# A change to a kernel

A Trainium2 kernel in Tile for eight cores. Each change is traced through the code before it is run; then its result is given, and at the end why.

## The inputs

From the reference program:

~~~python
kernel_name = 'mk_xattn_ffn_d1_seqx_r8_f5a9f1'
~~~

The reference program's inputs, by name, type and shape, before any split over the cores:

~~~text
x: bfloat16 [16, 256, 128]
ctx_1024: bfloat16 [16, 64, 128]
L0_xattn_Wk: bfloat16 [128, 128]
L0_xattn_Wv: bfloat16 [128, 128]
L0_xattn_bv: bfloat16 [128]
L0_xattn_Wq: bfloat16 [128, 128]
L0_xattn_bq: bfloat16 [128]
L0_xattn_Wo: bfloat16 [128, 128]
L0_xattn_bo: bfloat16 [128]
L0_ffn_Wr: bfloat16 [128, 8]
L0_ffn_br: bfloat16 [8]
L0_ffn_W1: bfloat16 [8, 128, 512]
L0_ffn_b1: bfloat16 [8, 512]
L0_ffn_g1: bfloat16 [8, 512]
L0_ffn_be1: bfloat16 [8, 512]
L0_ffn_W2: bfloat16 [8, 512, 128]
L0_ffn_b2: bfloat16 [8, 128]
L0_ffn_g2: bfloat16 [8, 128]
L0_ffn_be2: bfloat16 [8, 128]
~~~

## The kernel

This version passes the check below.

~~~python
import ml_dtypes
import numpy as np
from concourse import mybir
from concourse.libnrt import (
    PhysicalAddress,
    get_dma_mask_from_physical,
    logical_to_physical_core_id,
)
BF = mybir.dt.bfloat16
F16 = mybir.dt.float16
F32 = mybir.dt.float32
U32 = mybir.dt.uint32
AF = mybir.ActivationFunctionType
ALU = mybir.AluOpType
AX = mybir.AxisListType
ET = mybir.EngineType
EPS = 1e-5
CHIP = ("core_a", "core_b", "hbm")
def input_shard_spec():
    return {"x": (CHIP, None, None), "ctx_1024": (CHIP, None, None)}
def _route(arm, src_rank, dst_rank):
    base = arm.logical - arm.logical % 8
    s = logical_to_physical_core_id(base + src_rank, arm.node_id_4, trn_type="TRN2")
    d = logical_to_physical_core_id(base + dst_rank, arm.node_id_4, trn_type="TRN2")
    return PhysicalAddress.from_phys(d, node_id=arm.node_id_4), get_dma_mask_from_physical(s, d)
def kernel(tc, ins, outs):
    nc = tc.nc
    pe, act, dve, pool, sp = nc.tensor, nc.scalar, nc.vector, nc.gpsimd, nc.sync
    W = {k: ins["L0_ffn_" + k] for k in ("Wr", "br", "W1", "b1", "g1", "be1", "W2", "b2", "g2", "be2")}
    A = {k: ins["L0_xattn_" + k] for k in ("Wk", "Wv", "bv", "Wq", "bq", "Wo", "bo")}
    blob = np.zeros((128, 128 * 3 + 12 + 512), np.float32)
    eye = np.eye(128, dtype=np.float32)
    blob[:, 0:128] = eye
    blob[:, 128:256] = eye
    blob[127, 128:256] = -1.0
    blob[:, 255] = 0.0
    blob[0, 256 + 127] = 1.0
    for j in range(4):
        blob[j, 384 + j] = 1.0
        blob[j, 388 + j] = -1.0
        blob[4 + j, 388 + j] = 1.0
        blob[j, 396 + 128 * j:524 + 128 * j] = 1.0
    cdram = nc.inline_tensor(blob.astype(ml_dtypes.bfloat16), name="consts_bf")
    sb_cm = tc.sbuf_pool(name="sb", bufs=1)
    wk_cm = tc.sbuf_pool(name="wk", bufs=2)
    ps_cm = tc.psum_pool(name="ps", bufs=1)
    with sb_cm as sb, wk_cm as wk, ps_cm as ps:
        def T(shape, dt, name):
            return sb.tile(shape, dt, name=name)
        def PS(tag, shape, dt, name):
            return ps.tile(shape, dt, name=name, tag=tag, bufs={"z": 3, "h": 2, "a": 1, "s": 1, "m": 1}[tag])
        C = T([128, 908], BF, "C")
        IB = C[:, 0:128]
        X = T([128, 2, 2, 128], BF, "X")
        CTX = T([128, 128], BF, "CTX")
        WK, WQ, WV, WO = (T([128, 128], BF, n) for n in ("WK", "WQ", "WV", "WO"))
        W1 = T([128, 8, 512], BF, "W1")
        W2 = T([128, 8, 4, 128], BF, "W2")
        W1p = T([128, 8, 512], BF, "W1p")
        W2p = T([128, 8, 4, 128], BF, "W2p")
        GBR = T([16, 512], BF, "GBR")
        BQ = T([128, 2], BF, "BQ")
        BO = T([1, 128], BF, "BO")
        BR = T([1, 8], BF, "BR")
        WR = T([128, 8], BF, "WR")
        G2R = T([8, 128], BF, "G2R")
        FR = T([12, 2, 128], BF, "FR")
        B2R = T([8, 2, 128], BF, "B2R")
        ones = T([128, 128], BF, "ones")
        dve.memset(ones[:], 1.0)
        junk = T([128, 512], BF, "junk")
        dve.memset(junk[:], 0.0)
        IH = T([128, 128], F16, "IH")
        sp.dma_start(out=X[:], in_=ins["x"][:, :, :].rearrange("b (p a) d -> p b a d", a=2))
        act.dma_start(out=WQ[:], in_=A["Wq"][:, :])
        sp.dma_start(out=C[:, 0:396], in_=cdram[:, 0:396])
        act.dma_start(out=WK[:], in_=A["Wk"][:, :])
        act.preload_act_table_set("natural_log_exp_and_others")
        sp.dma_start(out=CTX[:], in_=ins["ctx_1024"][:, :, :].rearrange("b c d -> (b c) d"))
        sp.dma_start(out=WO[:], in_=A["Wo"][:, :])
        sp.dma_start(out=WV[:], in_=A["Wv"][:, :])
        pool.dma_start(out=BQ[:, 0:1], in_=A["bq"][:].rearrange("(p o) -> p o", o=1))
        pool.dma_start(out=BO[:], in_=A["bo"][:].rearrange("(o p) -> o p", o=1))
        pool.dma_start(out=BQ[:, 1:2], in_=A["bv"][:].rearrange("(p o) -> p o", o=1))
        pool.dma_start(out=GBR[0:8, :], in_=W["g1"][:, :])
        pool.dma_start(out=GBR[8:16, :], in_=W["be1"][:, :])
        pool.dma_start(out=W1p[127:128, :, :], in_=W["b1"][:, :].rearrange("(o e) f -> o e f", o=1))
        for e in range(0, 8, 2):
            sp.dma_start(out=W1[:, e:e + 2, :], in_=W["W1"][e:e + 2, :, :].rearrange("e d f -> d e f"))
            if e == 2:
                sp.dma_start(out=W2[:, 0:2], in_=W["W2"][0:2, :, :].rearrange("e (f c) d -> f e c d", c=4))
        for e in range(2, 8, 2):
            sp.dma_start(out=W2[:, e:e + 2], in_=W["W2"][e:e + 2, :, :].rearrange("e (f c) d -> f e c d", c=4))
        pool.dma_start(out=WR[:], in_=W["Wr"][:, :])
        pool.dma_start(out=BR[:], in_=W["br"][:].rearrange("(o p) -> o p", o=1))
        pool.memset(B2R[:], 0.0)
        pool.dma_start(out=C[0:12, 396:908], in_=cdram[0:12, 396:908])
        pool.memset(FR[:], 0.0)
        pool.dma_start(out=B2R[4:8], in_=W["b2"][:, :].rearrange("(g j) d -> j g d", g=2))
        pool.dma_start(out=G2R[:], in_=W["g2"][:, :])
        pool.dma_start(out=FR[4:8], in_=W["g2"][:, :].rearrange("(g j) d -> j g d", g=2))
        pool.dma_start(out=FR[8:12], in_=W["be2"][:, :].rearrange("(g j) d -> j g d", g=2))
        iota = T([128, 8], F32, "iota")
        pool.iota(iota[:], pattern=[[1, 8]], base=0, channel_multiplier=0, allow_small_or_imprecise_dtypes=True)
        eps1 = T([128, 1], F32, "eps1")
        dve.memset(eps1[:], EPS)
        xaT = T([128, 2, 256], F16, "xaT")
        dve.memset(xaT[:], 1.0)
        xnT = T([128, 4, 128], F16, "xnT")
        dve.memset(xnT[:], 1.0)
        VO = T([128, 2, 2, 128], F16, "VO")
        dve.memset(VO[:], 0.0)
        O512 = T([128, 32], BF, "O512")
        dve.memset(O512[:], 1.0 / 512)
        O128 = T([128, 32], BF, "O128")
        dve.memset(O128[:], 1.0 / 128)
        ONEH = T([1, 128], F16, "ONEH")
        dve.memset(ONEH[:], 1.0)
        jp = PS("z", [128, 512], F32, "jp")
        def warm(n, w=512):
            for _ in range(n):
                pe.matmul(jp[:, 0:w], lhsT=junk[:, 0:128], rhs=junk[:, 0:w], start=True, stop=True)
        XA = T([128, 4, 128], F16, "XA")
        XN = T([128, 4, 128], F16, "XN")
        st1 = T([128, 4, 6], F32, "st1")
        mv1 = T([128, 4, 2], F32, "mv1")
        lv1 = T([128, 4], F32, "lv1")
        rs1 = T([128, 4], F32, "rs1")
        P = T([128, 2, 2, 64], F16, "P")
        psm = T([128, 4], F32, "psm")
        nmx = T([128, 4], F32, "nmx")
        rinv = T([128, 4], F32, "rinv")
        PT = T([128, 2, 128], F16, "PT")
        X2 = T([128, 4, 128], F32, "X2")
        st2 = T([128, 4, 6], F32, "st2")
        mv2 = T([128, 4, 2], F32, "mv2")
        lv2s = T([128, 4], F32, "lv2s")
        rs2 = T([128, 4], F32, "rs2")
        def bn(b, src, st):
            for a in range(2):
                dve.bn_stats(st[:, 2 * b + a, :], src(2 * b + a))
        def ag(b, st, mv):
            for i in (2 * b, 2 * b + 1):
                dve.bn_aggr(mv[:, i, :], st[:, i, :])
        def rstd(b, mv, lv, rs):
            r = slice(2 * b, 2 * b + 2)
            act.activation(lv[:, r], mv[:, r, 1], AF.Ln, bias=eps1[:, 0:1])
            act.activation(rs[:, r], lv[:, r], AF.Exp, scale=-0.5)
        def norm(b, out, src, mv, rs):
            for i in (2 * b, 2 * b + 1):
                dve.tensor_scalar(out[:, i, :], src(i), mv[:, i, 0:1], rs[:, i:i + 1], op0=ALU.subtract, op1=ALU.mult)
        def turn(b, src, dst):
            tp = PS("h", [128, 2, 128], F16, "tp")
            for a in range(2):
                pe.transpose(tp[:, a, :], src[:, 2 * b + a, :], IH[:])
            return lambda: act.copy(dst, tp[0:127, :, :])
        xs = lambda i: X[:, i // 2, i % 2, :]
        x2s = lambda i: X2[:, i, :]
        W1P = {}
        def prep_w1(e, tag="z"):
            w1_p = PS(tag, [128, 512], F32, "w1_p")
            pe.matmul(w1_p[:], lhsT=C[:, 128:256], rhs=W1[:, e, :], start=True, stop=True)
            return lambda: act.copy(W1p[0:127, e, :], w1_p[0:127, :])
        GB = T([128, 8, 4, 2], BF, "GB")
        def prep_gb():
            gb_p = PS("m", [128, 4, 16], BF, "gb_p")
            for c in range(4):
                pe.transpose(gb_p[:, c, :], GBR[:, c::4], IB[0:16, 0:16])
            dve.tensor_copy(GB[:].rearrange("p e c s -> p c s e"), gb_p[:].rearrange("p c (s e) -> p c s e", s=2))
        def prep_w2(e):
            pool.tensor_tensor(W2p[:, e], W2[:, e], GB[:, e, :, 0:1].broadcast_to([128, 4, 128]), op=ALU.mult)
        CDB = T([8, 2, 4, 128], BF, "CDB")
        MK = T([8, 4], F32, "MK")
        CDP, CDRP = {}, {}
        def rows_a(g):
            if g == 0:
                CDP[0] = PS("a", [128, 2, 4, 2], F32, "cd_p")
            for j in range(4):
                for c in range(4):
                    pe.matmul(CDP[0][:, g, j, :], lhsT=W2[:, 4 * g + j, c, :], rhs=GB[:, 4 * g + j, c, :], start=c == 0, stop=c == 3)
        def rows_b():
            CDc = T([128, 2, 2, 4], BF, "CDc")
            dve.tensor_copy(CDc[:].rearrange("p g s j -> p g j s"), CDP[0][:])
            CDP[1] = CDc
        def rows_c():
            CDRP[0] = PS("a", [8, 2, 128], BF, "cdr_p")
            for g in range(2):
                pe.transpose(CDRP[0][:, g, :], CDP[1][:, g].rearrange("p s j -> p (s j)"), IB)
        CDR = T([8, 2, 128], BF, "CDR")
        def rows_d():
            dve.tensor_tensor(CDR[:], CDRP[0][:], B2R[:], op=ALU.add)
        def rows_e(j):
            act.activation(CDB[:, :, j, :], CDR[:], AF.Copy, scale=MK[:, j:j + 1])
        G2T = T([128, 8], F32, "G2T")
        DG = T([128, 8, 128], BF, "DG")
        def prep_g2t():
            g2_p = PS("a", [128, 8], BF, "g2_p")
            pe.transpose(g2_p[:], G2R[:], IB[0:8, 0:8])
            dve.tensor_copy(G2T[:], g2_p[:])
        def prep_dg(e):
            pool.tensor_scalar(DG[:, e, :], IB, G2T[:, e:e + 1], None, op0=ALU.mult)
        WRp = T([128, 8], F16, "WRp")
        def prep_wr():
            wr_p = PS("m", [128, 8], F32, "wr_p")
            pe.matmul(wr_p[:], lhsT=C[:, 128:256], rhs=WR[:], start=True, stop=False)
            pe.matmul(wr_p[:], lhsT=C[0:1, 256:384], rhs=BR[0:1, :], start=False, stop=True)
            dve.tensor_copy(WRp[:], wr_p[:])
        LG = T([128, 4, 8], F32, "LG")
        mx8 = T([128, 4, 8], F32, "mx8")
        ix8 = T([128, 4, 8], U32, "ix8")
        ixf = T([128, 4, 2], F32, "ixf")
        dl = T([128, 4], F32, "dl")
        ex = T([128, 4], F32, "ex")
        gk = T([128, 4, 2], F32, "gk")
        exq = T([128, 4], F32, "exq")
        geq = T([128, 4, 2, 8], F32, "geq")
        gate = T([128, 4, 8], F32, "gate")
        CM = T([128, 2, 2, 2, 12], BF, "CM")
        gte = T([128, 4, 2, 8], F32, "gte")
        def router(part):
            if part == 0:
                lg_p = PS("m", [128, 4, 8], F32, "lg_p")
                for i in range(4):
                    pe.matmul(lg_p[:, i, :], lhsT=xnT[:, i, :], rhs=WRp[:], start=True, stop=True)
                dve.tensor_copy(LG[:], lg_p[:])
            elif part == 1:
                for i in range(4):
                    dve.max(mx8[:, i, :], LG[:, i, :])
                for i in range(4):
                    dve.max_index(ix8[:, i, :], mx8[:, i, :], LG[:, i, :])
                dve.tensor_tensor(dl[:], mx8[:, :, 1], mx8[:, :, 0], op=ALU.subtract)
                dve.tensor_copy(ixf[:], ix8[:, :, 0:2])
                act.activation(ex[:], dl[:], AF.Exp)
            elif part == 2:
                dve.tensor_tensor(geq[:], iota[:].rearrange("p (a k e) -> p a k e", a=1, k=1).broadcast_to([128, 4, 2, 8]), ixf[:].rearrange("p a (k e) -> p a k e", e=1).broadcast_to([128, 4, 2, 8]), op=ALU.is_equal)
                dve.tensor_scalar(exq[:], ex[:], 1.0, None, op0=ALU.add)
            elif part == 3:
                dve.reciprocal(gk[:, :, 0], exq[:])
            elif part == 4:
                dve.tensor_tensor(gk[:, :, 1], gk[:, :, 0], ex[:], op=ALU.mult)
            elif part == 5:
                dve.tensor_tensor(gte[:], geq[:], gk[:].rearrange("p a (k e) -> p a k e", e=1).broadcast_to([128, 4, 2, 8]), op=ALU.mult)
            elif part == 6:
                dve.tensor_tensor(gate[:], gte[:, :, 0, :], gte[:, :, 1, :], op=ALU.add)
            else:
                for g in range(2):
                    dve.tensor_copy(CM[:, :, g, :, 8:12], gate[:, :, 4 * g:4 * g + 4].rearrange("p (b a) e -> p b a e", b=2))
        OUT = T([128, 2, 2, 128], BF, "OUT")
        RCV = T([128, 7, 2, 256], BF, "RCV")
        H, HQ, Z, ST, ACC, WW, WWQ, VEE, R1, R2, S2, MSB, PR, GC = ({} for _ in range(14))
        def mm1(i, hc):
            b, e = i // 8, i % 8
            xr = xnT[:, 2 * b:2 * b + 2, :].rearrange("p a t -> p (a t)")
            if hc == 0:
                H[i] = wk.tile([128, 4, 256], BF, name="H", bufs=4)
                HQ[i] = wk.tile([128, 4, 256], BF, name="HQ", bufs=4)
            hp = PS("h", [128, 2, 256], F32, "hp")
            for k in range(2):
                pe.matmul(hp[:, k, :], lhsT=W1p[:, e, 2 * hc + k::4], rhs=xr, start=True, stop=True)
            act.activation(H[i][:, 2 * hc:2 * hc + 2, :], hp[:], AF.Relu)
        def sq(i, hc):
            hs = slice(2 * hc, 2 * hc + 2)
            eng = pool if hc == 0 and i >= 9 and i < 15 else dve
            eng.tensor_tensor(HQ[i][:, hs, :], H[i][:, hs, :], H[i][:, hs, :], op=ALU.mult)
        def mm2(i):
            g, j, e = i // 4, i % 4, i % 8
            if j % 2 == 0:
                Z[g, j // 2] = PS("z", [128, 2, 256], F32, "zt")
            z = Z[g, j // 2]
            for c in range(4):
                pe.matmul(z[:, j % 2, :], lhsT=W2p[:, e, c, :], rhs=H[i][:, c, :], start=c == 0 and j % 2 == 0, stop=False)
        def stat(i):
            g, j = i // 4, i % 4
            if j == 0:
                ST[g] = PS("s", [128, 2, 2, 4, 32], F32, "st")
            for s, src in ((0, H[i]), (1, HQ[i])):
                for t in range(2):
                    for c in ((0, 1, 2, 3) if s == 0 else (2, 3, 0, 1)):
                        pe.matmul(ST[g][:, t, s, j, :], lhsT=src[:, c, 128 * t:128 * t + 128], rhs=O512[:], start=c == (0, 2)[s], stop=c == (3, 1)[s])
        def s1a(g):
            st = ST[g][:, :, :, :, 0]
            MSB[g] = wk.tile([128, 2, 8], BF, name="MSb")
            msq = wk.tile([128, 2, 4], F32, name="msq")
            ve = wk.tile([128, 2, 4], F32, name="ve")
            lv = wk.tile([128, 2, 4], F32, name="lv")
            VEE[g] = wk.tile([128, 2, 4], F32, name="vee")
            m = wk.tile([128, 2, 4], F32, name="m")
            dve.tensor_copy(m[:], st[:, :, 0, :])
            dve.tensor_tensor(msq[:], m[:], m[:], op=ALU.mult)
            dve.scalar_tensor_tensor(ve[:], st[:, :, 1, :], EPS, msq[:], op0=ALU.add, op1=ALU.subtract)
            dve.tensor_scalar(ve[:], ve[:], EPS, None, op0=ALU.max)
            S1[g] = m, ve, lv
        S1 = {}
        def s1c(g):
            m, ve, lv = S1[g]
            act.activation(lv[:], ve[:], AF.Ln)
            act.activation(MSB[g][:, :, 4:8], lv[:], AF.Exp, scale=0.5)
            dve.tensor_copy(MSB[g][:, :, 0:4], m[:])
            dve.tensor_scalar(VEE[g][:], ve[:], EPS, None, op0=ALU.mult)
        def s1b(g):
            r1_p = PS("m", [8, 2, 128], BF, "r1_p")
            for t in range(2):
                pe.transpose(r1_p[:, t, :], MSB[g][:, t, :], IB)
            R1[g] = wk.tile([8, 256], BF, name="R1")
            dve.tensor_copy(R1[g][:], r1_p[:].rearrange("p t d -> p (t d)"))
        def s2u(g, k):
            for j in (2 * k, 2 * k + 1):
                pe.matmul(Z[g, k][:, j % 2, :], lhsT=CDB[:, g % 2, j, :], rhs=R1[g][:], start=False, stop=j % 2 == 1)
        def s2a(g, k, e1=act, e2=dve):
            if k == 0:
                WW[g] = wk.tile([128, 4, 256], BF, name="WW")
                WWQ[g] = wk.tile([128, 4, 256], BF, name="WWQ")
            ks = slice(2 * k, 2 * k + 2)
            if e1 is act:
                act.activation(WW[g][:, ks, :], Z[g, k][:], AF.Relu)
            else:
                dve.tensor_scalar(WW[g][:, ks, :], Z[g, k][:], 0.0, None, op0=ALU.max)
            if e2 is act:
                act.activation(WWQ[g][:, ks, :], WW[g][:, ks, :], AF.Square)
            else:
                e2.tensor_tensor(WWQ[g][:, ks, :], WW[g][:, ks, :], WW[g][:, ks, :], op=ALU.mult)
        def s2b(g):
            S2[g] = PS("m", [128, 2, 2, 4, 32], F32, "s2")
            for j in range(4):
                for s, src in ((0, WW[g]), (1, WWQ[g])):
                    for t in range(2):
                        pe.matmul(S2[g][:, t, s, j, :], lhsT=src[:, j, 128 * t:128 * t + 128], rhs=O128[:], start=True, stop=True)
        LV2, MU2 = {}, {}
        def s2c(g):
            s2 = S2[g][:, :, :, :, 0]
            msq2 = wk.tile([128, 2, 4], F32, name="msq2")
            v2 = wk.tile([128, 2, 4], F32, name="v2")
            LV2[g] = wk.tile([128, 2, 4], F32, name="lv2")
            MU2[g] = wk.tile([128, 2, 4], F32, name="mu2")
            dve.tensor_copy(MU2[g][:], s2[:, :, 0, :])
            dve.tensor_tensor(msq2[:], MU2[g][:], MU2[g][:], op=ALU.mult)
            dve.tensor_tensor(v2[:], s2[:, :, 1, :], msq2[:], op=ALU.subtract)
            dve.scalar_tensor_tensor(v2[:], v2[:], 0.0, VEE[g][:], op0=ALU.max, op1=ALU.add)
            V2[g] = v2
        V2 = {}
        def s2l(g):
            act.activation(LV2[g][:], V2[g][:], AF.Ln)
            act.activation(LV2[g][:], LV2[g][:], AF.Exp, scale=-0.5)
        def s2d(g):
            b, gg = g // 2, g % 2
            cm = CM[:, b, gg]
            gsl = gate[:, 2 * b:2 * b + 2, 4 * gg:4 * gg + 4]
            dve.tensor_tensor(cm[:, :, 0:4], LV2[g][:], gsl, op=ALU.mult)
            dve.scalar_tensor_tensor(cm[:, :, 4:8], cm[:, :, 0:4], -1.0, MU2[g][:], op0=ALU.mult, op1=ALU.mult)
        def s2e(g):
            r2_p = PS("m", [12, 2, 128], BF, "r2_p")
            for t in range(2):
                pe.transpose(r2_p[:, t, :], CM[:, g // 2, g % 2, t, :], IB)
            R2[g] = wk.tile([12, 256], BF, name="R2")
            dve.tensor_copy(R2[g][:], r2_p[:].rearrange("p t d -> p (t d)"))
        def s3a(g, k, tag="m"):
            if k == 0:
                PR[g] = wk.tile([128, 4, 256], BF, name="PR")
            gc = PS(tag, [128, 2, 256], F32, "gc")
            for kk in range(2):
                pe.matmul(gc[:, kk, :], lhsT=C[0:12, 396 + 128 * (2 * k + kk):524 + 128 * (2 * k + kk)], rhs=R2[g][:], start=True, stop=True)
            ks = slice(2 * k, 2 * k + 2)
            dve.tensor_tensor(PR[g][:, ks, :], gc[:], WW[g][:, ks, :], op=ALU.mult)
        def s3b(g, k):
            gg, b = g % 2, g // 2
            if k == 0:
                if gg == 0:
                    ACC[b] = PS("a", [128, 2, 128], F32, "acc")
                for t in range(2):
                    pe.matmul(ACC[b][:, t, :], lhsT=R2[g][:, 128 * t:128 * t + 128], rhs=FR[:, gg, :], start=gg == 0 and t == 0, stop=False)
            for t in range(2):
                for j in (2 * k, 2 * k + 1):
                    pe.matmul(ACC[b][:, t, :], lhsT=PR[g][:, j, 128 * t:128 * t + 128], rhs=DG[:, 4 * gg + j, :], start=False, stop=gg == 1 and j == 3 and t == 1)
            if gg == 1 and k == 1:
                dve.tensor_tensor(OUT[:, b], ACC[b][:], X2[:, 2 * b:2 * b + 2, :], op=ALU.add)
        def nmax(b, t_p):
            dve.tensor_reduce(nmx[:, 2 * b:2 * b + 2], t_p[:], axis=AX.X, op=ALU.max, negate=True)
        def expo(b, t_p):
            for a in range(2):
                i = 2 * b + a
                act.activation(P[:, b, a, :], t_p[:, a, :], AF.Exp, bias=nmx[:, i:i + 1], accum_out=psm[:, i:i + 1])
        def scores(b, tag):
            t_p = PS(tag, [128, 2, 64], F32, "t_p")
            for a in range(2):
                pe.matmul(t_p[:, a, :], lhsT=xaT[:, b, 128 * a:128 * a + 128], rhs=MQ[:, 64 * b:64 * b + 64], start=True, stop=True)
            return t_p
        def ptrans(b):
            pt_p = PS("h", [128, 128], F16, "pt_p")
            pe.transpose(pt_p[:], P[:, b].rearrange("p a k -> p (a k)"), IH[:])
            dve.tensor_copy(PT[:, b, :], pt_p[:])
            dve.reciprocal(rinv[:, 2 * b:2 * b + 2], psm[:, 2 * b:2 * b + 2])
        def attend(b):
            o_p = PS("s", [128, 2, 128], F32, "o_p")
            pe.matmul(o_p[:], lhsT=PT[:, b, :], rhs=VO[:, b], start=True, stop=True)
            for a in range(2):
                i = 2 * b + a
                dve.scalar_tensor_tensor(X2[:, i, :], o_p[:, a, :], rinv[:, i:i + 1], X[:, b, a, :], op0=ALU.mult, op1=ALU.add)
        with tc.manual_schedule(engines={ET.PE, ET.Activation, ET.DVE, ET.Pool}):
            warm(6)
            bn(0, xs, st1)
            ag(0, st1, mv1)
            rstd(0, mv1, lv1, rs1)
            WQC = T([128, 128], F16, "WQC")
            dve.tensor_tensor(WQC[:, 0:127], WQ[:, 0:127], WQ[:, 127:128].broadcast_to([128, 127]), op=ALU.subtract)
            dve.bn_stats(st1[:, 2, :], X[:, 1, 0, :])
            dve.tensor_copy(IH[:], IB)
            dve.tensor_copy(WQC[:, 127:128], BQ[:, 0:1])
            norm(0, XA, xs, mv1, rs1)
            gt_p = PS("m", [128, 128], F32, "gt_p")
            pe.matmul(gt_p[:], lhsT=WK[:], rhs=WQC[:], start=True, stop=True)
            cT_p = PS("a", [128, 128], BF, "cT_p")
            pe.transpose(cT_p[:], CTX[:], IB)
            wo_p = PS("s", [128, 128], BF, "wo_p")
            pe.transpose(wo_p[:], WO[:], IB)
            GT = T([128, 128], F16, "GT")
            act.mul(GT[:], gt_p[:], float(1.0 / np.sqrt(128.0)))
            cdup = T([128, 2, 2, 64], BF, "cdup")
            act.copy(cdup[:], cT_p[:].rearrange("p (b o k) -> p b o k", b=2, o=1).broadcast_to([128, 2, 2, 64]))
            woT = T([128, 128], BF, "woT")
            dve.tensor_copy(woT[:], wo_p[:])
            x0 = turn(0, XA, xaT[0:127, 0, :].rearrange("p (a t) -> p a t", a=2))
            x0()
            m_p = PS("m", [128, 128], F32, "m_p")
            pe.matmul(m_p[:], lhsT=GT[:], rhs=cdup[:, :, 0, :], start=True, stop=True)
            dve.bn_stats(st1[:, 3, :], X[:, 1, 1, :])
            MQ = T([128, 128], F16, "MQ")
            dve.tensor_copy(MQ[:], m_p[:])
            hv_p = PS("h", [128, 128], F32, "hv_p")
            pe.matmul(hv_p[:], lhsT=WV[:], rhs=woT[:], start=True, stop=True)
            HV = T([128, 128], F16, "HV")
            act.copy(HV[:], hv_p[:])
            ag(1, st1, mv1)
            t0 = scores(0, "s")
            nmax(0, t0)
            rstd(1, mv1, lv1, rs1)
            vo_p = PS("a", [128, 2, 128], F32, "vo_p")
            for b in range(2):
                pe.matmul(vo_p[:, b, :], lhsT=cdup[:, b].rearrange("p a k -> p (a k)"), rhs=HV[:], start=True, stop=False)
                pe.matmul(vo_p[:, b, :], lhsT=ones[0:1, :], rhs=BO[0:1, :], start=False, stop=False)
                pe.matmul(vo_p[:, b, :], lhsT=BQ[:, 1:2].broadcast_to([128, 128]), rhs=woT[:], start=False, stop=True)
            expo(0, t0)
            norm(1, XA, xs, mv1, rs1)
            dve.tensor_copy(VO[0:64, :, 0, :], vo_p[0:64, :, :])
            dve.tensor_copy(VO[64:128, :, 1, :], vo_p[64:128, :, :])
            ptrans(0)
            w0 = prep_w1(0)
            w0()
            attend(0)
            x1 = turn(1, XA, xaT[0:127, 1, :].rearrange("p (a t) -> p a t", a=2))
            x1()
            w1 = prep_w1(1)
            w1()
            bn(0, x2s, st2)
            ag(0, st2, mv2)
            rstd(0, mv2, lv2s, rs2)
            dve.tensor_copy(MK[:], C[0:8, 388:392])
            w2 = prep_w1(2)
            prep_gb()
            w2()
            t1 = scores(1, "m")
            norm(0, XN, x2s, mv2, rs2)
            warm(1)
            nmax(1, t1)
            n0 = turn(0, XN, xnT[0:127, 0:2, :])
            n0()
            prep_w2(0)
            prep_w2(1)
            w3 = prep_w1(3, "a")
            for i in range(17):
                q, r = i // 4, i % 4
                if q >= 1 and r == 1:
                    s1a(q - 1)
                if i < 16:
                    mm1(i, 0)
                    sq(i, 0)
                    mm1(i, 1)
                if i == 0:
                    w3()
                    expo(1, t1)
                if i == 1:
                    ptrans(1)
                if 1 <= i < 5:
                    prep_w1(3 + i, "a")()
                if i == 2:
                    bn(1, x2s, st2)
                    ag(1, st2, mv2)
                    rstd(1, mv2, lv2s, rs2)
                    prep_wr()
                if i == 3:
                    n1 = turn(1, XN, xnT[0:127, 2:4, :])
                    n1()
                if 2 <= i < 8:
                    prep_w2(i)
                if i == 3:
                    prep_g2t()
                if i == 7:
                    for e in range(8):
                        prep_dg(e)
                if i == 4:
                    router(0)
                if i == 5:
                    router(1)
                if q >= 1 and r == 1:
                    s1c(q - 1)
                if q >= 2 and r == 1:
                    s3a(q - 2, 1)
                if q >= 1 and r == 3:
                    s2b(q - 1)
                    s2c(q - 1)
                    s2l(q - 1)
                if i == 6:
                    router(2)
                    router(3)
                if i < 16:
                    sq(i, 1)
                if i == 1:
                    attend(1)
                if i == 2:
                    norm(1, XN, x2s, mv2, rs2)
                if i == 6:
                    for part in (4, 5, 6, 7):
                        router(part)
                if i == 16:
                    s2e(2)
                    mm2(15)
                    stat(15)
                    s3a(2, 0)
                    break
                if i >= 1:
                    mm2(i - 1)
                if q >= 1 and r == 2:
                    s2u(q - 1, 0)
                    s2a(q - 1, 0)
                    s2u(q - 1, 1)
                    s2a(q - 1, 1)
                if q >= 2 and r == 0:
                    s2e(q - 2)
                if q >= 2 and r == 1:
                    s3b(q - 2, 0)
                if i == 5:
                    rows_c()
                    rows_d()
                    for j in range(4):
                        rows_e(j)
                if i >= 1:
                    stat(i - 1)
                if q >= 2 and r == 0:
                    s3a(q - 2, 0)
                if q >= 2 and r == 1:
                    s3b(q - 2, 1)
                if i == 4:
                    rows_a(0)
                    rows_a(1)
                    rows_b()
                if q >= 1 and r == 1:
                    s1b(q - 1)
                if q >= 1 and r == 3:
                    s2d(q - 1)
            s1a(3)
            s1c(3)
            s3b(2, 0)
            s1b(3)
            s3a(2, 1)
            s2u(3, 0)
            s2u(3, 1)
            s2a(3, 0, act, dve)
            s2a(3, 1, dve, act)
            s3b(2, 1)
            s2b(3)
            s2c(3)
            s2l(3)
            s2d(3)
            s2e(3)
            s3a(3, 0)
            s3a(3, 1, "h")
            s3b(3, 0)
            s3b(3, 1)
        o = outs[0][:, :, :].rearrange("(r b) (p a) d -> p r b (a d)", b=2, a=2)
        n_in = None
        with tc.collective(replica_groups=[list(range(8))], shared_outs=[RCV[:]], sems=1) as cc:
            (recv,) = cc.sems
            for arm in tc.SwitchCoreId([ET.Pool, ET.SP], n=256):
                rank = arm.logical % 8
                if rank:
                    pa, mask = _route(arm, rank, 0)
                    cc.remote_dma(RCV[:, rank - 1], OUT[:].rearrange("p b a d -> p b (a d)"), remote_sem=recv, pid=pa.pnc, routing_id=pa.rid, dma_engine_mask=mask)
                else:
                    total = sum(_route(arm, r, 0)[1].bit_count() for r in range(1, 8))
                    cc.wait_entry_barrier(synchronizes=[RCV[:]])
                    cc.wait_inc(recv, total, acquire=[RCV[:]])
                    sp.dma_start(out=o[:, 0], in_=OUT[:].rearrange("p b a d -> p b (a d)"))
                    sp.dma_start(out=o[:, 1:8], in_=RCV[:])
~~~

## The check

Each version is built for the chip and then run in the instruction-level simulator with its race detector on. The run must end, and the outputs must be finite and agree with the reference within bounds. A version can fail by a data race, a semaphore race, a deadlock, NaN or inf, wrong values, a read of memory that it has not written, or a refusal by the build. The simulator fills memory that was never written with NaN and refuses most reads of bytes that still belong to an earlier tile. Tile gives a tile its slot at its first write; tiles of one tag take their slots in the order in which the code first writes them, while other ready work may be reordered; a deadlock over slots is found when the kernel is built.

## Change 1, to the kernel above

~~~diff
--- before.py
+++ after.py
@@ -64,7 +64,7 @@
         BR = T([1, 8], BF, "BR")
         WR = T([128, 8], BF, "WR")
         G2R = T([8, 128], BF, "G2R")
-        FR = T([12, 2, 128], BF, "FR")
+        FR = T([128, 2, 128], BF, "FR")
         B2R = T([8, 2, 128], BF, "B2R")
         ones = T([128, 128], BF, "ones")
         dve.memset(ones[:], 1.0)
@@ -94,7 +94,7 @@
         pool.dma_start(out=WR[:], in_=W["Wr"][:, :])
         pool.dma_start(out=BR[:], in_=W["br"][:].rearrange("(o p) -> o p", o=1))
         pool.memset(B2R[:], 0.0)
-        pool.dma_start(out=C[0:12, 396:908], in_=cdram[0:12, 396:908])
+        pool.dma_start(out=C[:, 396:908], in_=cdram[:, 396:908])
         pool.memset(FR[:], 0.0)
         pool.dma_start(out=B2R[4:8], in_=W["b2"][:, :].rearrange("(g j) d -> j g d", g=2))
         pool.dma_start(out=G2R[:], in_=W["g2"][:, :])
@@ -149,8 +149,8 @@
         def norm(b, out, src, mv, rs):
             for i in (2 * b, 2 * b + 1):
                 dve.tensor_scalar(out[:, i, :], src(i), mv[:, i, 0:1], rs[:, i:i + 1], op0=ALU.subtract, op1=ALU.mult)
-        def turn(b, src, dst):
-            tp = PS("h", [128, 2, 128], F16, "tp")
+        def turn(b, src, dst, tag="h"):
+            tp = PS(tag, [128, 2, 128], F16, "tp")
             for a in range(2):
                 pe.transpose(tp[:, a, :], src[:, 2 * b + a, :], IH[:])
             return lambda: act.copy(dst, tp[0:127, :, :])
@@ -160,7 +160,7 @@
         def prep_w1(e, tag="z"):
             w1_p = PS(tag, [128, 512], F32, "w1_p")
             pe.matmul(w1_p[:], lhsT=C[:, 128:256], rhs=W1[:, e, :], start=True, stop=True)
-            return lambda: act.copy(W1p[0:127, e, :], w1_p[0:127, :])
+            return lambda eng=act.copy: eng(W1p[0:127, e, :], w1_p[0:127, :])
         GB = T([128, 8, 4, 2], BF, "GB")
         def prep_gb():
             gb_p = PS("m", [128, 4, 16], BF, "gb_p")
@@ -169,32 +169,30 @@
             dve.tensor_copy(GB[:].rearrange("p e c s -> p c s e"), gb_p[:].rearrange("p c (s e) -> p c s e", s=2))
         def prep_w2(e):
             pool.tensor_tensor(W2p[:, e], W2[:, e], GB[:, e, :, 0:1].broadcast_to([128, 4, 128]), op=ALU.mult)
-        CDB = T([8, 2, 4, 128], BF, "CDB")
+        CDB = T([128, 2, 4, 128], BF, "CDB")
+        MSP = [T([128, 2, 128], BF, f"MSP{k}") for k in range(2)]
         MK = T([8, 4], F32, "MK")
-        CDP, CDRP = {}, {}
+        CDRP = {}
+        CDc = T([128, 2, 2, 4], BF, "CDc")
         def rows_a(g):
-            if g == 0:
-                CDP[0] = PS("a", [128, 2, 4, 2], F32, "cd_p")
+            cd_p = PS("a", [128, 4, 2], F32, "cd_p")
             for j in range(4):
                 for c in range(4):
-                    pe.matmul(CDP[0][:, g, j, :], lhsT=W2[:, 4 * g + j, c, :], rhs=GB[:, 4 * g + j, c, :], start=c == 0, stop=c == 3)
-        def rows_b():
-            CDc = T([128, 2, 2, 4], BF, "CDc")
-            dve.tensor_copy(CDc[:].rearrange("p g s j -> p g j s"), CDP[0][:])
-            CDP[1] = CDc
+                    pe.matmul(cd_p[:, j, :], lhsT=W2[:, 4 * g + j, c, :], rhs=GB[:, 4 * g + j, c, :], start=c == 0, stop=c == 3)
+            dve.tensor_copy(CDc[:, g].rearrange("p s j -> p j s"), cd_p[:])
         def rows_c():
             CDRP[0] = PS("a", [8, 2, 128], BF, "cdr_p")
             for g in range(2):
-                pe.transpose(CDRP[0][:, g, :], CDP[1][:, g].rearrange("p s j -> p (s j)"), IB)
+                pe.transpose(CDRP[0][:, g, :], CDc[:, g].rearrange("p s j -> p (s j)"), IB)
         CDR = T([8, 2, 128], BF, "CDR")
         def rows_d():
             dve.tensor_tensor(CDR[:], CDRP[0][:], B2R[:], op=ALU.add)
         def rows_e(j):
-            act.activation(CDB[:, :, j, :], CDR[:], AF.Copy, scale=MK[:, j:j + 1])
+            dve.tensor_scalar(CDB[0:8, :, j, :], CDR[:], MK[:, j:j + 1], None, op0=ALU.mult)
         G2T = T([128, 8], F32, "G2T")
         DG = T([128, 8, 128], BF, "DG")
         def prep_g2t():
-            g2_p = PS("a", [128, 8], BF, "g2_p")
+            g2_p = PS("m", [128, 8], BF, "g2_p")
             pe.transpose(g2_p[:], G2R[:], IB[0:8, 0:8])
             dve.tensor_copy(G2T[:], g2_p[:])
         def prep_dg(e):
@@ -215,7 +213,7 @@
         exq = T([128, 4], F32, "exq")
         geq = T([128, 4, 2, 8], F32, "geq")
         gate = T([128, 4, 8], F32, "gate")
-        CM = T([128, 2, 2, 2, 12], BF, "CM")
+        CM = T([128, 2, 2, 2, 128], BF, "CM")
         gte = T([128, 4, 2, 8], F32, "gte")
         def router(part):
             if part == 0:
@@ -230,8 +228,8 @@
                     dve.max_index(ix8[:, i, :], mx8[:, i, :], LG[:, i, :])
                 dve.tensor_tensor(dl[:], mx8[:, :, 1], mx8[:, :, 0], op=ALU.subtract)
                 dve.tensor_copy(ixf[:], ix8[:, :, 0:2])
+            elif part == 2:
                 act.activation(ex[:], dl[:], AF.Exp)
-            elif part == 2:
                 dve.tensor_tensor(geq[:], iota[:].rearrange("p (a k e) -> p a k e", a=1, k=1).broadcast_to([128, 4, 2, 8]), ixf[:].rearrange("p a (k e) -> p a k e", e=1).broadcast_to([128, 4, 2, 8]), op=ALU.is_equal)
                 dve.tensor_scalar(exq[:], ex[:], 1.0, None, op0=ALU.add)
             elif part == 3:
@@ -260,7 +258,7 @@
             act.activation(H[i][:, 2 * hc:2 * hc + 2, :], hp[:], AF.Relu)
         def sq(i, hc):
             hs = slice(2 * hc, 2 * hc + 2)
-            eng = pool if hc == 0 and i >= 9 and i < 15 else dve
+            eng = pool if hc == 0 and 3 <= i < 15 else dve
             eng.tensor_tensor(HQ[i][:, hs, :], H[i][:, hs, :], H[i][:, hs, :], op=ALU.mult)
         def mm2(i):
             g, j, e = i // 4, i % 4, i % 8
@@ -279,7 +277,7 @@
                         pe.matmul(ST[g][:, t, s, j, :], lhsT=src[:, c, 128 * t:128 * t + 128], rhs=O512[:], start=c == (0, 2)[s], stop=c == (3, 1)[s])
         def s1a(g):
             st = ST[g][:, :, :, :, 0]
-            MSB[g] = wk.tile([128, 2, 8], BF, name="MSb")
+            MSB[g] = MSP[g % 2]
             msq = wk.tile([128, 2, 4], F32, name="msq")
             ve = wk.tile([128, 2, 4], F32, name="ve")
             lv = wk.tile([128, 2, 4], F32, name="lv")
@@ -298,10 +296,10 @@
             dve.tensor_copy(MSB[g][:, :, 0:4], m[:])
             dve.tensor_scalar(VEE[g][:], ve[:], EPS, None, op0=ALU.mult)
         def s1b(g):
-            r1_p = PS("m", [8, 2, 128], BF, "r1_p")
+            r1_p = PS("m", [128, 2, 128], BF, "r1_p")
             for t in range(2):
                 pe.transpose(r1_p[:, t, :], MSB[g][:, t, :], IB)
-            R1[g] = wk.tile([8, 256], BF, name="R1")
+            R1[g] = wk.tile([128, 256], BF, name="R1")
             dve.tensor_copy(R1[g][:], r1_p[:].rearrange("p t d -> p (t d)"))
         def s2u(g, k):
             for j in (2 * k, 2 * k + 1):
@@ -348,17 +346,17 @@
             dve.tensor_tensor(cm[:, :, 0:4], LV2[g][:], gsl, op=ALU.mult)
             dve.scalar_tensor_tensor(cm[:, :, 4:8], cm[:, :, 0:4], -1.0, MU2[g][:], op0=ALU.mult, op1=ALU.mult)
         def s2e(g):
-            r2_p = PS("m", [12, 2, 128], BF, "r2_p")
+            r2_p = PS("m", [128, 2, 128], BF, "r2_p")
             for t in range(2):
                 pe.transpose(r2_p[:, t, :], CM[:, g // 2, g % 2, t, :], IB)
-            R2[g] = wk.tile([12, 256], BF, name="R2")
+            R2[g] = wk.tile([128, 256], BF, name="R2")
             dve.tensor_copy(R2[g][:], r2_p[:].rearrange("p t d -> p (t d)"))
         def s3a(g, k, tag="m"):
             if k == 0:
                 PR[g] = wk.tile([128, 4, 256], BF, name="PR")
             gc = PS(tag, [128, 2, 256], F32, "gc")
             for kk in range(2):
-                pe.matmul(gc[:, kk, :], lhsT=C[0:12, 396 + 128 * (2 * k + kk):524 + 128 * (2 * k + kk)], rhs=R2[g][:], start=True, stop=True)
+                pe.matmul(gc[:, kk, :], lhsT=C[:, 396 + 128 * (2 * k + kk):524 + 128 * (2 * k + kk)], rhs=R2[g][:], start=True, stop=True)
             ks = slice(2 * k, 2 * k + 2)
             dve.tensor_tensor(PR[g][:, ks, :], gc[:], WW[g][:, ks, :], op=ALU.mult)
         def s3b(g, k):
@@ -384,13 +382,13 @@
             for a in range(2):
                 pe.matmul(t_p[:, a, :], lhsT=xaT[:, b, 128 * a:128 * a + 128], rhs=MQ[:, 64 * b:64 * b + 64], start=True, stop=True)
             return t_p
-        def ptrans(b):
-            pt_p = PS("h", [128, 128], F16, "pt_p")
+        def ptrans(b, tag="h"):
+            pt_p = PS(tag, [128, 128], F16, "pt_p")
             pe.transpose(pt_p[:], P[:, b].rearrange("p a k -> p (a k)"), IH[:])
             dve.tensor_copy(PT[:, b, :], pt_p[:])
             dve.reciprocal(rinv[:, 2 * b:2 * b + 2], psm[:, 2 * b:2 * b + 2])
-        def attend(b):
-            o_p = PS("s", [128, 2, 128], F32, "o_p")
+        def attend(b, tag="s"):
+            o_p = PS(tag, [128, 2, 128], F32, "o_p")
             pe.matmul(o_p[:], lhsT=PT[:, b, :], rhs=VO[:, b], start=True, stop=True)
             for a in range(2):
                 i = 2 * b + a
@@ -466,6 +464,9 @@
             prep_w2(0)
             prep_w2(1)
             w3 = prep_w1(3, "a")
+            w3(dve.tensor_copy)
+            for z0 in (MSP[0], MSP[1], CDB, CM):
+                pool.memset(z0[:], 0.0)
             for i in range(17):
                 q, r = i // 4, i % 4
                 if q >= 1 and r == 1:
@@ -474,99 +475,99 @@
                     mm1(i, 0)
                     sq(i, 0)
                     mm1(i, 1)
-                if i == 0:
-                    w3()
-                    expo(1, t1)
-                if i == 1:
-                    ptrans(1)
+                    if i == 0:
+                        expo(1, t1)
+                    if q >= 1 and r == 1:
+                        s1c(q - 1)
+                    if q >= 1 and r == 2:
+                        s1b(q - 1)
+                    if q >= 2 and r == 0:
+                        s2l(q - 2)
+                    if i == 4:
+                        n1 = turn(1, XN, xnT[0:127, 2:4, :], "m")
+                    if i == 3:
+                        norm(1, XN, x2s, mv2, rs2)
+                    sq(i, 1)
                 if 1 <= i < 5:
-                    prep_w1(3 + i, "a")()
+                    prep_w1(3 + i, "a")(dve.tensor_copy)
+                if i == 4:
+                    n1()
+                if 2 <= i < 8:
+                    prep_w2(i)
+                if 4 <= i < 8:
+                    prep_dg(2 * i - 8)
+                    prep_dg(2 * i - 7)
                 if i == 2:
+                    attend(1, "m")
                     bn(1, x2s, st2)
                     ag(1, st2, mv2)
                     rstd(1, mv2, lv2s, rs2)
-                    prep_wr()
-                if i == 3:
-                    n1 = turn(1, XN, xnT[0:127, 2:4, :])
-                    n1()
-                if 2 <= i < 8:
-                    prep_w2(i)
-                if i == 3:
-                    prep_g2t()
-                if i == 7:
-                    for e in range(8):
-                        prep_dg(e)
-                if i == 4:
-                    router(0)
-                if i == 5:
-                    router(1)
-                if q >= 1 and r == 1:
-                    s1c(q - 1)
-                if q >= 2 and r == 1:
-                    s3a(q - 2, 1)
-                if q >= 1 and r == 3:
-                    s2b(q - 1)
-                    s2c(q - 1)
-                    s2l(q - 1)
                 if i == 6:
                     router(2)
                     router(3)
-                if i < 16:
-                    sq(i, 1)
-                if i == 1:
-                    attend(1)
-                if i == 2:
-                    norm(1, XN, x2s, mv2, rs2)
-                if i == 6:
+                if i == 7:
                     for part in (4, 5, 6, 7):
                         router(part)
+                if q >= 2 and r == 0:
+                    s2d(q - 2)
+                if q >= 2 and r == 1:
+                    s2e(q - 2)
                 if i == 16:
-                    s2e(2)
-                    mm2(15)
-                    stat(15)
-                    s3a(2, 0)
                     break
+                if q >= 2 and r == 3:
+                    s3b(q - 2, 1)
                 if i >= 1:
                     mm2(i - 1)
+                if q >= 2 and r == 1:
+                    s3a(q - 2, 0)
+                if q >= 2 and r == 2:
+                    s3b(q - 2, 0)
+                if i == 1:
+                    ptrans(1, "m")
+                if i == 3:
+                    prep_wr()
+                if i == 5:
+                    router(0)
+                if i >= 1:
+                    stat(i - 1)
+                if i == 5:
+                    router(1)
+                if q >= 2 and r == 1:
+                    s3a(q - 2, 1)
+                if i == 3:
+                    prep_g2t()
+                if 2 <= i < 4:
+                    rows_a(i - 2)
+                if i == 4:
+                    rows_c()
+                    rows_d()
+                    for j in range(4):
+                        rows_e(j)
                 if q >= 1 and r == 2:
                     s2u(q - 1, 0)
                     s2a(q - 1, 0)
                     s2u(q - 1, 1)
                     s2a(q - 1, 1)
-                if q >= 2 and r == 0:
-                    s2e(q - 2)
-                if q >= 2 and r == 1:
-                    s3b(q - 2, 0)
-                if i == 5:
-                    rows_c()
-                    rows_d()
-                    for j in range(4):
-                        rows_e(j)
-                if i >= 1:
-                    stat(i - 1)
-                if q >= 2 and r == 0:
-                    s3a(q - 2, 0)
-                if q >= 2 and r == 1:
-                    s3b(q - 2, 1)
-                if i == 4:
-                    rows_a(0)
-                    rows_a(1)
-                    rows_b()
-                if q >= 1 and r == 1:
-                    s1b(q - 1)
                 if q >= 1 and r == 3:
-                    s2d(q - 1)
+                    s2b(q - 1)
+                    s2c(q - 1)
+            mm2(15)
+            stat(15)
+            s2l(2)
             s1a(3)
+            s2d(2)
             s1c(3)
-            s3b(2, 0)
+            s2e(2)
+            s3a(2, 0)
             s1b(3)
-            s3a(2, 1)
             s2u(3, 0)
             s2u(3, 1)
             s2a(3, 0, act, dve)
             s2a(3, 1, dve, act)
+            s3a(2, 1)
+            s2b(3)
+            s3b(2, 0)
             s3b(2, 1)
-            s2b(3)
             s2c(3)
             s2l(3)
             s2d(3)
~~~

### Trace

1. The diff, hunk by hunk.
 - `FR`: 12 to 128 partitions. `C[:, 396:908]` is now loaded on every partition.
 - `turn` takes a PSUM tag; the closure from `prep_w1` takes an engine function.
 - `CDB` becomes `[128, 2, 4, 128]`; `MSP[0..1]` are new `[128, 2, 128]` tiles; `CDc` moves out. `rows_a(g)` takes one "a" bank per group and copies it itself; `rows_e` moves from ScalarE to VectorE; `g2_p` moves from "a" to "m".
 - `CM`'s last dimension goes from 12 to 128. The `ex` exponential moves from router part 1 to part 2.
 - `sq` uses pool for `3 <= i < 15`, hc 0. `MSB[g]` is `MSP[g % 2]`.
 - `r1_p`, `R1`, `r2_p`, `R2` go to 128 partitions; `s3a` contracts over 128.
 - `ptrans` and `attend` take tags.
 - Before the loop: `w3(dve.tensor_copy)` and four pool memsets.
 - The loop body and the tail are reordered: `s1b`, `s2l`, `s2d`, `s2e`, `s3a`, `s3b` move to other trips.

2. Do the widened contractions read unwritten rows? `pool.memset(FR[:], 0.0)` covers all 128 rows, and the `g2` and `be2` DMAs then fill 4:12. The blob is 128 rows high and zero outside rows 0..3 in columns 396 and up, so the full load of `C` is in bounds. `pool.memset(z0[:], 0.0)` covers MSP, CDB and CM before the loop. `rows_e` overwrites `CDB[0:8]`, `s1c` overwrites MSP columns 0:8, and `s2d` and router part 7 overwrite CM columns 0:12. The transposes write all 128 partitions of `r1_p` and `r2_p`. Unused rows are therefore 0 on both sides of each product.

3. Are the operands legal? In `dve.tensor_scalar(CDB[0:8, :, j, :], CDR[:], MK[:, j:j + 1], ...)` everything is SBUF from partition 0 and the scalar is an F32 column. `dve.tensor_copy(W1p[0:127, e, :], w1_p[0:127, :])` reads PSUM, which VectorE may do. The pool squares and memsets touch SBUF only; the Trainium skill's PSUM page bars GpSimd from PSUM, and none of these is in PSUM.

4. Does the single "m" bank deadlock early on? `t1` takes it before the loop and its last reader `expo(1, t1)` is in trip 0. Trip 1 takes `pt_p`, trip 2 `o_p`, trip 3 `wr_p` then `g2_p`. Trip 4 takes the `turn` tile, read by `n1()` in the same trip. Trip 5 takes `lg_p`, trip 6 `r1_p`, trip 7 `s2`. Each is read out before the next is first written in program order.

5. Does the "a" bank overlap? `w3` is now copied out before the loop. `prep_w1(4)` in trip 1, `prep_w1(5)` and `rows_a(0)` in trip 2, `prep_w1(6)` and `rows_a(1)` in trip 3, `prep_w1(7)` and `cdr_p` in trip 4 each have their VectorE reader straight after. `ACC[0]` opens at trip 10 and is read by `s3b(1, 1)` at trip 15; `ACC[1]` opens in the tail. No second user falls between.

6. Are the moved producers ahead of their consumers? `prep_wr` at trip 3 precedes `router(0)` at 5. `n1()` at 4 fills `xnT[:, 2:4]`, which `router(0)` at 5 and `mm1(8)` need. `prep_g2t` at 3 precedes `prep_dg(0)` at 4, and `prep_dg(7)` at trip 7 precedes `s3b(0, 0)` at 10. `rows_e` at 4 precedes `s2u(0, 0)` at 6. `router(2)` at 6 reads `dl` from trip 5. `gate` is complete at trip 7, before `s2d(0)` at 8.

7. The group pipeline, first trips for g = 0. `s1a(0)` and `s1c(0)` run at i = 5, after `stat(3)` at i = 4. `s1b(0)` then `s2u(0, 0)` run at 6, and `s2b(0)`, `s2c(0)` at 7. At i = 8, q = 2 and r = 0, so `s2l(0)` runs inside the `if i < 16:` body and `s2d(0)` runs later in the same trip. `s2l` writes LV2[0] and `s2d` reads it. `s2e(0)` and both `s3a(0, *)` come at 9, `s3b(0, 0)` at 10, `s3b(0, 1)` at 11. Closed.

8. The middle trip for g = 1: i = 12, q = 3, r = 0. `s2l(1)` and then `s2d(1)` run, by the same lines. Closed.

9. The last trip: i = 16, so q = 4 and r = 0. Does `s2l(2)` still come before `s2d(2)`? The call
 `if q >= 2 and r == 0:` / `s2l(q - 2)`
 is indented under `if i < 16:`, beside `mm1` and `sq(i, 1)`, so it is skipped at i = 16. The later
 `if q >= 2 and r == 0:` / `s2d(q - 2)`
 stands at loop level, ahead of `if i == 16:` / `break`, so `s2d(2)` does run here. After the break the tail calls `mm2(15)`, `stat(15)`, `s2l(2)`, `s1a(3)`, and then `s2d(2)` again.

10. Is LV2[2] written anywhere before that first `s2d(2)`? `s2c(2)` at i = 15 runs `LV2[g] = wk.tile([128, 2, 4], F32, name="lv2")`, so the dictionary entry exists and Python raises no KeyError. `s2c` writes `MU2[g]`, `msq2` and `v2`, but not LV2. The only writers of LV2 are the two activations in `s2l`: `act.activation(LV2[g][:], V2[g][:], AF.Ln)` and the Exp in place. Neither has been issued for g = 2. The first `s2d(2)` does
 `dve.tensor_tensor(cm[:, :, 0:4], LV2[g][:], gsl, op=ALU.mult)`
 on a tile with no earlier write. Its other operands, `gate` and `MU2[2]`, are written.

11. Can the schedule rescue the read? VectorE is under `manual_schedule`, and a dependency runs from an earlier write to a later read. The only write traced ahead of the read would have to be `s2l(2)`, which is traced after it; against the read it is a write after a read. The wk pool has two slots for "lv2", which belonged to LV2[0] and LV2[1], and LV2[2] has received none by a write of its own. The bytes under that read are thus an earlier tile's or nobody's. The second `s2d(2)` would later repair CM, so the final values alone need not expose it, but the read itself is illegal.

12. Remaining tail places. The second `s2d(2)` follows `s2l(2)` and precedes `s2e(2)`. `s2u(3, *)` follows `s1b(3)`. `s2b(3)` follows both `s2a(3, *)`, and both `s3a(2, *)` have drained the "m" bank before it. `ACC[1]` is opened by `s3b(2, 0)` after `ACC[0]` was read at trip 15. Reuse of MSP[1] by g = 3 comes after `s1b(1)` at trip 10. The collective is unchanged.

13. Weighing. Widened operands, engine moves and bank order close. One fault remains and is certain on every schedule: at i = 16 `s2d(2)` reads LV2[2] before its first write, because `s2l` is guarded by `i < 16` and `s2d` is not. The forecast is a refusal as a read of a tile that was never written or whose bytes belong to an earlier tile. A slot cycle found by the build, with the read ahead of the write that gives the slot, is a less likely form of the same fault.

Verdict before the run: it reads memory that it has not written, or goes out of bounds (chance of passing: 4 in 100).

### Result

The version read memory that it had not written, or went out of bounds.

~~~text
concourse.bass_interp.WorkerFailure: Worker process crashed during simulation: 1 (exit code 1), 2 (exit code 1), 3 (exit code 1), 4 (exit code 1), 5 (exit code 1), 6 (exit code 1), 7 (exit code 1), 8 (exit code 1)
Worker 1 raised RuntimeError: Attempt to read data for sbuf tensor lv2_1175 (id: 152) accessed memory that's potentially conflicting with
- lv2_749 (line 331, id: 108)
(The other workers' errors are in this exception's `raised`, and on stderr.)
~~~

## Trying a fix

Steps 9 to 11 found this: `lv2_1175` (id 152) is LV2[2], read by the unguarded `s2d(2)` at i = 16; `lv2_749` (line 331, id 108) is an earlier lv2 tile, likely LV2[0]. The loop call must stop below 16; the tail already has `s2d(2)`.

~~~diff
--- before.py
+++ after.py
@@ -509,5 +509,5 @@
                     for part in (4, 5, 6, 7):
                         router(part)
-                if q >= 2 and r == 0:
+                if 2 <= q < 4 and r == 0:
                     s2d(q - 2)
                 if q >= 2 and r == 1:
~~~

With q below 4 the loop calls s2d only for g = 0 and 1, each after its s2l; the tail writes LV2[2] before its only s2d(2), still ahead of s2e(2). No tile or bank is added, and LV2[0] is done at i = 8. The tail order of the m and a banks, recounted, closes. What remains is a second fault in the large reordering, hidden because the simulation stopped here; that weighs little. Chance of passing: 91 in 100.

The patched version passed the check.

The pass confirms that the premature call in the loop was the fault, and that no second fault hid behind it in the simulator; the patched version was not run on a chip. The patch cures the fault. It removes only the call at i = 16, which the tail's `s2d(2)` made needless, and gives up no part of the change. The other hunks were run only together, so none is proven alone.

## Why change 1 failed

The rule that decides is the check's own: most reads, this VectorE one among them, may not touch memory that was never written or bytes that still belong to an earlier tile, and a tile gets its slot at its first write, not when `s2c` makes it. Before the change, trip 15 ran `s2l(2)` ahead of `s2d(2)`, and trip 16 called neither.

By the code, a chip would likely be unharmed (not run): the tail's `s2d(2)` rewrites the eight columns of CM that the early call wrote, before `s2e(2)` reads them.

The trace in hindsight. Steps 9 and 10 decided it, and they hold. The result settles two doubts: step 11's "an earlier tile's or nobody's" is an earlier tile's, and step 13's alternative of a slot cycle at build did not occur, since the simulator ran. The pass of the patched version agrees with the closures of steps 2 to 8 and 12 in the simulator.

To carry over. When a software-pipelined loop is reordered and its last trip breaks out early, check at that trip that every consumer still called has had its producer called first, whatever guards the two stand under. A consumer that the tail calls again, after its producer, is a sign that the loop's call came too early.
